# A change to a kernel

A Trainium2 kernel in raw Bass for eight cores. Each change is traced through the code before it is run; then its result is given, and at the end why.

## The inputs

From the reference program:

~~~python
kernel_name = 'mk_flamingo_gated_d4_seqx_r8_3bc8b9'
~~~

The reference program's inputs, by name, type and shape, before any split over the cores:

~~~text
x: float32 [16, 64, 512]
ctx_4096: float32 [16, 64, 512]
mask_1x1xSxS2_ff0: float32 [1, 1, 64, 64]
g_xattn: float32 [4]
g_ffn: float32 [4]
L0_xattn_Wq: float32 [512, 512]
L0_xattn_bq: float32 [512]
L0_xattn_Wk: float32 [512, 512]
L0_xattn_bk: float32 [512]
L0_xattn_Wv: float32 [512, 512]
L0_xattn_bv: float32 [512]
L0_ffn_router_w: float32 [8, 512]
L0_ffn_router_b: float32 [8]
L0_ffn_A: float32 [8, 16, 512]
L0_ffn_Bm: float32 [8, 512, 16]
L1_xattn_Wq: float32 [512, 512]
L1_xattn_Wk: float32 [512, 128]
L1_xattn_Wv: float32 [512, 128]
L1_xattn_Wo: float32 [512, 512]
L1_ffn_W: float32 [512, 512]
L1_ffn_bias: float32 [512]
L1_ffn_A: float32 [16, 16, 512]
L1_ffn_Bf: float32 [16, 512, 16]
L1_ffn_coeffs: float32 [16]
L1_ffn_scales: float32 [16]
L2_xattn_q_proj_w: float32 [4096, 512]
L2_xattn_k_proj_w: float32 [1024, 512]
L2_xattn_v_proj_w: float32 [1024, 512]
L2_xattn_o_proj_w: float32 [512, 4096]
L2_xattn_q_norm_w: float32 [128]
L2_xattn_k_norm_w: float32 [128]
L2_ffn_w_gate: float32 [1376, 512]
L2_ffn_w_up: float32 [1376, 512]
L2_ffn_w_down: float32 [512, 1376]
L3_xattn_Wq: float32 [1536, 512]
L3_xattn_Wk: float32 [384, 512]
L3_xattn_Wv: float32 [384, 512]
L3_xattn_Wo: float32 [512, 1536]
L3_ffn_w_gate_up: float32 [2752, 512]
L3_ffn_w_down: float32 [512, 1376]
~~~

## The kernel

This version passes the check below. Parts that the changes do not touch are left out, as marked.

~~~python
from contextlib import ExitStack
import numpy as np
import concourse.bass as bass
from concourse import mybir
F32 = mybir.dt.float32
F32R = mybir.dt.float32r
ALU = mybir.AluOpType
ACT = mybir.ActivationFunctionType
AX = mybir.AxisListType
CORES = 8
P = 128
B, S, D = 16, 64, 512
TOK = B * S
T = TOK // P
KC = D // P
HALF = TOK // 2
OWN_B = B // CORES
assert OWN_B * S == P and T == CORES
# ... lines 19 to 27 stand in the diff
F1_ER = 256
FF = 1376
FF_CUTS = [(0, 512), (512, 512), (1024, FF - 1024)]
FF_BLOCKS = -(-FF // P)
REP = 4
L2_KV, L2_HD = 8, 128
# ... lines 34 to 42 stand in the diff
    gate_up = [(f"{m}{c}", i, KC * n) for c, (_, n) in enumerate(FF_CUTS) for i, m in enumerate("gu")]
    down = [(f"d{c}", 2, -(-n // P) * D) for c, (_, n) in enumerate(FF_CUTS)]
    return gate_up + down
# ... lines 46 to 62 stand in the diff
    return sizes.get(name, PIECE)
# ... lines 64 to 74 left out
def carve(region, sizes, at=0):
    parts = {}
    for name, shape in sizes.items():
        n = int(np.prod(shape))
        part = region[:, at:at + n]
        if len(shape) > 1:
            axes = "abcd"[:len(shape)]
            part = part.rearrange(f"p ({' '.join(axes)}) -> p {' '.join(axes)}", **dict(zip(axes, shape)))
        parts[name] = part
        at += n
    return parts, at
class Ring:
    def __init__(self, psum, banks, ready, drained):
        self.psum, self.banks, self.ready, self.drained = psum, banks, ready, drained
        self.at, self.n = {}, 0
    def fill(self, pe, key):
        n, depth = self.n, len(self.banks)
        self.at[key] = n
        self.n += 1
        if n >= depth:
            pe.wait_ge(self.drained[n % depth], n // depth)
        return self.psum[:, self.banks[n % depth], :]
    def filled(self, eng, key):
        n = self.at[key]
        eng.wait_ge(self.ready, n + 1)
        return self.psum[:, self.banks[n % len(self.banks)], :]
    def bank(self, key):
        return self.psum[:, self.banks[self.at[key] % len(self.banks)], :]
    def out(self, key):
        return self.drained[self.at[key] % len(self.banks)]
    def copied(self, eng, key):
        n, depth = self.at[key], len(self.banks)
        eng.wait_ge(self.drained[n % depth], n // depth + 1)
def build(nc, x_d, ctx_d, l0w_d, stream_d, f2_d, params_d, consts_d, out):
    queue = plan_stream()
    pieces = [name for kind, name in queue if kind == "ring"]
    piece_at = {name: i for i, name in enumerate(pieces)}
# ... lines 112 to 118 stand in the diff
            return scope.enter_context(nc.sbuf_tensor(name, shape, dt))
        def sem(name):
            return top.enter_context(nc.semaphore(name))
        psum = top.enter_context(nc.psum_tensor("psum", [P, 8, 512], F32))
        X = sb("X", [P, D])
        xn = sb("xn", [P, 2, D])
        xT = sb("xT", [P, KC, P])
        ctx_own = sb("ctx_own", [P, KC, P])
        consts = sb("consts", [P, CONST_COLS])
        params = sb("params", [P, PARAM_COLS])
        ring = sb("ring", [P, RING, PIECE])
# ... lines 130 to 138 left out
        qk_norm = sb("qk_norm", [P, 1])
        abs_part = sb("abs_part", [P, 3, 3])
# ... lines 141 to 154 stand in the diff
        area_ar = sb("area_ar", [P, A_COLS], F32R)
        area_br = sb("area_br", [P, B_COLS], F32R)
        m, _ = carve(area_ar, {"ctx_hi": (KC, TOK), "ctx_lo": (KC, TOK), "xa_hi": (KC, HALF), "xa_lo": (KC, HALF),
# ... lines 158 to 165 stand in the diff
                                "l2_kss": (2, 4), "l2_kms": (2, 4), "l2_rk": (2, 4)})
        l2_k, l2_v, l2_vs, l2_kr, l2_sq, l2_kss, l2_kms, l2_rk = (m[n] for n in ("l2_k", "l2_v", "l2_vs", "l2_kr", "l2_sq", "l2_kss", "l2_kms", "l2_rk"))
        l1, a1 = carve(area_a, {"k": (2, P), "vt": (P,), "v": (OWN_B, 4, 2 * L1_HD), "q": (L1_REP, P), "d": (4, 2 * L1_REP, S),
                                "pt": (4, L1_REP, P), "o": (L1_REP, P), "xa": (2, P), "y": (D,),
# ... lines 170 to 178 stand in the diff
        m, a3 = carve(area_ar, {"hi": (FF_BLOCKS, P), "lo": (FF_BLOCKS, P), "x_hi": (KC, P), "x_lo": (KC, P)}, a2)
        ff.update(m)
# ... lines 181 to 187 stand in the diff
            return consts[:, at:at + n]
        def param(name):
            at, n = PARAM[name]
            return params[:, at:at + n]
        consts_in, params_in, own_in = sem("consts_in"), sem("params_in"), sem("own_in")
        x_in = [sem(f"x_in{i}") for i in range(2)]
# ... lines 194 to 208 stand in the diff
        l1_exp, l1_p_ready = sem("l1_exp"), sem("l1_p_ready")
        l2_squared, l2_meaned, l2_rq_ready, l2_shifted, l2_exp, l2_p_ready, l2_o_read = (sem(f"l2_{n}") for n in ("squared", "meaned", "rq_ready", "shifted", "exp", "p_ready", "o_read"))
        l3_xs_ready, l3_exp, l3_p_ready, l3_o_read = (sem(f"l3_{n}") for n in ("xs_ready", "exp", "p_ready", "o_read"))
        abs_ready, abs_row_ready, w_scaled = sem("abs_ready"), sem("abs_row_ready"), sem("w_scaled")
        rounded, f2_ready = sem("rounded"), sem("f2_ready")
        f2_x_hi, f2_h_hi, ff_d_read = sem("f2_x_hi"), sem("f2_h_hi"), sem("ff_d_read")
        dve_chain = sem("dve_chain")
        stored = sem("stored")
        gemm = Ring(psum, (0, 1), sem("gemm_ready"), [sem(f"gemm_drained{i}") for i in range(2)])
        turn = Ring(psum, (4, 5), sem("turn_ready"), [sem(f"turn_drained{i}") for i in range(2)])
        quad = Ring(psum, (2, 3, 6, 7), sem("quad_ready"), [sem(f"quad_drained{i}") for i in range(4)])
        last_read = {}
        f2_mats = [[i for i, (_, m, _) in enumerate(FF_PIECES) if m == k] for k in range(3)]
        def tile_rows(t):
            return X[:, :] if t == 0 else x_others[:, t - 1, :]
# ... lines 224 to 229 stand in the diff
            ident, ones, swap, pair = (const(n) for n in ("ident", "ones", "swap", "pair"))
            def product(dst, terms, first=True, last=True):
                for n, (lhs, rhs) in enumerate(terms):
                    mm = nc.tensor.matmul(dst, lhs, rhs, start=first and n == 0, stop=last and n == len(terms) - 1)
                return mm
            def split_terms(a, b):
# ... lines 236 to 243 stand in the diff
                for _ in range(n):
                    mm = nc.tensor.matmul(dst, ident, consts[:, 0:D], start=True, stop=True)
                return mm
# ... lines 247 to 253 stand in the diff
                        at = (2 * half + kc) * P
# ... lines 255 to 259 left out
            def l0_terms(hi, lo, w_hi, w_lo, kc, ht, half):
                w = tuple(a[:, kc, ht * P:(ht + 1) * P] for a in (w_hi, w_lo))
                x = tuple(a[:, kc, half * HALF:(half + 1) * HALF] for a in (hi, lo))
                return split_terms(w, x)
# ... lines 264 to 276 left out
            def l0_keys(ht, half):
                dst = gemm.fill(pe, ("l0k", ht, half))
                terms = [t for kc in range(KC) for t in l0_terms(ctx_hi, ctx_lo, wk_hi, wk_lo, kc, ht, half)]
                product(dst, terms).then_inc(gemm.ready, 1)
            def l0_turn(t):
                dst = turn.fill(pe, ("l0x", t))
                pe.wait_ge(xn_ready, t + 1)
# ... lines 284 to 299 stand in the diff
                        gemm.copied(pe, ("l0q", ht, t // 4))
                    for r in range(4):
                        part = slice(32 * r, 32 * r + 32)
                        for b in range(2):
                            tok = slice(t * P + b * S, t * P + (b + 1) * S)
# ... lines 305 to 311 stand in the diff
            for n, (ht, half) in enumerate([(2, 0), (2, 1), (3, 0), (3, 1)]):
# ... lines 313 to 320 left out
            l0_queries(1, 1)
# ... lines 322 to 366 stand in the diff
                pe.wait_ge(l2_ks_ready, half + 1)
# ... lines 368 to 398 stand in the diff
            w = weights("f0")
            dst = gemm.fill(pe, "f0y")
# ... lines 401 to 407 stand in the diff
            turned(2)
# ... lines 409 to 414 left out
            for r in range(L1_REP):
                for g in range(4):
                    part = slice(32 * g, 32 * g + 32)
                    for b in range(OWN_B):
                        tok = slice(b * S, (b + 1) * S)
# ... lines 420 to 425 stand in the diff
            l2_turn_keys(1)
# ... lines 427 to 543 left out
            def feed_forward(layer):
# ... lines 545 to 551 stand in the diff
                def done(name, ring_):
# ... lines 553 to 627 left out
        def _(sp):
# ... lines 629 to 635 left out
            sp.dma_start(params[:, :], params_d).then_inc(params_in, 16)
            sp.dma_start(x_others[:, 3:7, :], rows[:, 4:8, :]).then_inc(x_in[1], 16)
            for i in range(2):
                cols = slice(2 * i, 2 * i + 2)
                sp.dma_start(wq_in[:, cols, :], l0w_d[1, :, 2 * i * D:2 * (i + 1) * D].rearrange("p (k n) -> p k n", k=2)).then_inc(wq_in_sem[i], 16)
            sp.dma_start(ctx_own[:, :, :], ctx_d.rearrange("k p n -> p k n")[:, :, 0:P]).then_inc(own_in, 16)
            for kind, name in queue:
# ... lines 643 to 656 stand in the diff
        @block.gpsimd
        def _(pool):
# ... lines 659 to 669 left out
            root(1, 2, 2)
# ... lines 671 to 684 stand in the diff
                pool.wait_ge(l2_rk_ready, half + 1)
                k = l2_kr[:, half, :].rearrange("p (j d) -> p j d", j=4)
                nc.gpsimd.tensor_tensor(k, k, l2_rk[:, half, :].unsqueeze(2).to_broadcast([P, 4, L2_HD]), ALU.mult).then_inc(l2_ks_ready, 1)
# ... lines 688 to 700 left out
        def _(act):
            loads = 0
            def copy(dst, src, function=ACT.Copy, **kw):
                return nc.scalar.activation(dst, src, function, **kw)
            def evacuate(ring_, key, dst, src, function=ACT.Copy, **kw):
                copy(dst, src, function, **kw).then_inc(ring_.out(key), 1)
# ... lines 707 to 719 left out
            def l0_hi(t):
# ... lines 721 to 723 left out
                copy(l0_xt(t)[0], by_chunk(src)).then_inc(x_hi_done, 1)
            def l0_queries(ht, half):
# ... lines 726 to 735 stand in the diff
            l0_hi(2)
            l0_hi(3)
            for kc in range(KC):
                act.wait_ge(wq_in_sem[kc // 2], 16)
                copy(wq_hi[:, kc, :], wq_in[:, kc, :]).then_inc(wq_hi_done, 1)
            act.wait_ge(params_in, 16)
# ... lines 742 to 750 left out
# ... lines 751 to 830 stand in the diff
# ... lines 831 to 837 left out
# ... lines 838 to 847 stand in the diff
                    key = ("qt", layer, j)
                    evacuate(turn, key, a["q"][0:hd, j, :, :].rearrange("p h n -> p (h n)"), turn.filled(act, key)[0:hd, :])
                for j in range(groups):
                    if layer == 2:
# ... lines 852 to 854 left out
                        for h in range(REP):
                            ins = copy(a["sq"][:, h, :], src[:, h * hd:(h + 1) * hd], ACT.Square, accum_out=a["ss"][:, j, h:h + 1])
# ... lines 857 to 937 left out
        def _(dve):
            V = nc.vector
            steps = 0
            def mark(ins):
                nonlocal steps
                steps += 1
                ins.then_inc(dve_chain, 1)
            def settle():
                dve.wait_ge(dve_chain, steps)
            def link(ins):
                mark(ins)
                settle()
# ... lines 950 to 1024 left out
            l0_lo(6)
# ... lines 1026 to 1064 stand in the diff
            turn.copied(dve, "l0y")
# ... lines 1066 to 1068 left out
            V.tensor_copy(f0["h"], src[:, F0_E:F0_N]).then_inc(gemm.out("f0h"), 1)
# ... lines 1070 to 1120 left out
            def f2_scales():
                V.tensor_scalar(w_scale[:, :], turn.filled(dve, "abs")[:, 0:3], 1.0 / (FF * D), None, ALU.mult).then_inc(turn.out("abs"), 1)
# ... lines 1123 to 1125 left out
                link(V.tensor_tensor(gate[:, 1:2], w_scale[:, 0:1], w_scale[:, 1:2], ALU.mult))
# ... lines 1127 to 1133 stand in the diff
            def attention(layer, a, hd, groups, exp_done, p_ready):
# ... lines 1135 to 1191 left out
                        ins = V.tensor_tensor(ff["lo"][0:rows, blk, :], src[0:rows, i * P:(i + 1) * P], ff["hi"][0:rows, blk, :], ALU.subtract)
# ... lines 1193 to 1226 left out
    for c, (at, n) in enumerate(FF_CUTS):
# ... lines 1228 to 1232 left out
    part = {}
# ... lines 1234 to 1260 left out
    f2 = ff_layout(w["L2_ffn_w_gate"], w["L2_ffn_w_up"], w["L2_ffn_w_down"])
    f2 = np.concatenate([f2[n] for n, _, _ in FF_PIECES], 1)
    l0w = np.stack([cols(w["L0_xattn_Wk"].T), cols(w["L0_xattn_Wq"].T)])
    params = np.zeros((P, PARAM_COLS), np.float32)
    values = {"bv": w["L0_xattn_bv"], "f1_bias": w["L1_ffn_bias"], "mask": np.concatenate([w["mask_1x1xSxS2_ff0"].reshape(S, S)] * 2, 0),
              "router_b": w["L0_ffn_router_b"], "gates": np.concatenate([w["g_xattn"], w["g_ffn"]]),
              "bq": w["L0_xattn_bq"].reshape(KC, P).T, "bk": w["L0_xattn_bk"].reshape(KC, P).T,
              "q_norm": w["L2_xattn_q_norm_w"].reshape(P, 1), "k_norm": w["L2_xattn_k_norm_w"].reshape(P, 1),
              "coeffs": np.repeat(w["L1_ffn_coeffs"], F1_ER // 16).reshape(2, P).T,
              "scales": np.repeat(w["L1_ffn_scales"], F1_ER // 16).reshape(2, P).T}
    for name, a in values.items():
        at, n = PARAM[name]
# ... lines 1273 to 1279 left out
        at, n = CONST[name]
        consts[:, at:at + n] = a
    maps = []
    for core in range(CORES):
# ... lines 1284 to 1293 left out
    ins = [nc.dram_tensor(n, a.shape, mybir.dt.from_np(a.dtype), kind="ExternalInput").ap() for n, a in maps[0].items()]
# ... lines 1295 to 1298 left out
~~~

## The check

Each version is built for the chip and then run in the instruction-level simulator with its race detector on. The run must end, and the outputs must be finite and agree with the reference within bounds. A version can fail by a data race, a semaphore race, a deadlock, NaN or inf, wrong values, a read of memory that it has not written, or a refusal by the build. The simulator fills memory that was never written with NaN and refuses most reads of bytes that still belong to an earlier tile.

## Change 1, to the kernel above

~~~diff
--- before.py
+++ after.py
@@ -19,9 +19,8 @@
 EPS = 1e-5
 L0_H, L0_HD = 16, 32
 HT = L0_H // 4
-L0_PE_TILES = 5
-POOL_TILES = (6, 7)
-EXP_ORDER = (0, 1, 6, 2, 3, 7, 4, 5)
+PAIRS = L0_H // 2
+E_BUFS = 3
 F0_E, F0_R, F0_SCALING = 8, 16, 8.0 / 16
 F0_N = F0_E + P
 L1_KV, L1_REP, L1_HD = 8, 4, 16
@@ -34,9 +33,10 @@
 L3_KV, L3_HD = 4, 96
 L3_KVD = L3_KV * L3_HD
 PIECE = 2048
-RING = 4
+RING, RING_MORE = 4, 2
+SLOTS = RING + RING_MORE
 START_WARM = 4
-LN_WARM = {1: 2, 2: 5, 3: 5, 4: 4, 5: 4, 6: 3, 7: 4}
+LN_WARM = {1: 0, 2: 1, 3: 5, 4: 4, 5: 4, 6: 3, 7: 4}
 SOFTMAX_WARM = {2: (5, 1), 3: (2, 1)}
 MAGIC = 1.5 * 2.0 ** 23
 def ff_pieces():
@@ -46,17 +46,20 @@
 FF_PIECES = ff_pieces()
 FF_COLS = sum(n for _, _, n in FF_PIECES)
 def plan_stream():
-    f2 = [("f2", n) for n, _, _ in FF_PIECES]
     def pieces(*names):
         return [("ring", n) for n in names]
-    queue = pieces("l0v", "l1kv", "l2k0", "l2k1", "f0", "l2v0") + f2[:2] + pieces("l2v1", "l1q") + f2[2:5]
-    queue += pieces("l1o") + f2[5:7] + pieces("f1ab", "f1w") + f2[7:]
+    def f2(*names):
+        return [("f2", n) for n in names]
+    queue = pieces("l0v", "l1kv", "l2k0", "l2k1") + f2("g0", "u0", "g1", "g2") + pieces("f0", "l1q") + f2("u1", "d0", "d1")
+    queue += pieces("l2v0", "l2v1") + f2("u2", "d2") + pieces("l1o", "f1ab", "f1w")
     for layer, groups in ((2, L2_KV), (3, L3_KV)):
         if layer == 3:
             queue += pieces("l3kv0", "l3kv1")
         queue += pieces(*(f"l{layer}{m}{j}" for m in "qo" for j in range(groups)))
     return queue + pieces(*(f"f3{n}" for n, _, _ in FF_PIECES))
-F2_ABS = {"l1q": (0, 1), "l1s": (2, 3, 4), "l1": (5,), "f1": (6, 7, 8)}
+F2_HOME = {"u1": 0, "d0": 2048, "d1": 4096, "u2": 6144, "d2": 7552, "g0": 10240, "u0": 12288, "g1": 14336, "g2": 16384}
+F2_ABS = {"l0s0": ("g0",), "l0s1": ("u0",), "l0s2": ("g1",), "l0s3": ("g2",), "l1q": ("u1", "d0"), "exp1": ("d1",), "exp2": ("u2",), "l1": ("d2",)}
+F2_ABS_ORDER = [n for names in F2_ABS.values() for n in names]
 def piece_size(name):
     sizes = {"l1kv": 2 * KC * P, "f0": KC * F0_N + D} | {f"l3kv{i}": KC * L3_KVD for i in range(2)}
     sizes |= {f"l3q{j}": KC * REP * L3_HD for j in range(L3_KV)} | {f"f3{n}": size for n, _, size in FF_PIECES}
@@ -112,7 +115,7 @@
     f2_at = {}
     col = 0
     for name, m, n in FF_PIECES:
-        f2_at[name] = (len(f2_at), m, col, n)
+        f2_at[name] = (len(f2_at), m, F2_HOME[name], n, col)
         col += n
     with ExitStack() as top:
         def sb(name, shape, dt=F32, scope=top):
@@ -141,14 +144,15 @@
         abs_row = sb("abs_row", [P, 3])
         w_scale = sb("w_scale", [P, 3])
         w_inv = sb("w_inv", [P, 3])
-        l0_part = sb("l0_part", [P, T - L0_PE_TILES, S])
+        l0_m = sb("l0_m", [P, HT, S])
         l0_mx = sb("l0_mx", [P, S])
+        l0_mxb = sb("l0_mxb", [P, S])
+        l0_f = sb("l0_f", [P, HT - 1, S])
+        l0_part = sb("l0_part", [P, HT - 1, S])
+        l0_fs = sb("l0_fs", [P, HT - 1, S])
         l0_red = sb("l0_red", [P, S])
-        l0_mh = sb("l0_mh", [S, 2, S])
-        l0_mxb = sb("l0_mxb", [P, S])
-        l0_sum = sb("l0_sum", [P, S])
         l0_rs = sb("l0_rs", [P, S])
-        A_COLS, B_COLS = 20 * TOK, L0_H * T * S + HT * TOK + 2 * TOK + (T - 1) * D
+        A_COLS, B_COLS = 20 * TOK, 17 * TOK + TOK // 2
         with ExitStack() as s:
             area_a = sb("area_a", [P, A_COLS], F32, s)
             area_b = sb("area_b", [P, B_COLS], F32, s)
@@ -158,8 +162,18 @@
                                "wk_hi": (KC, D), "wk_lo": (KC, D), "wq_hi": (KC, D), "wq_lo": (KC, D)})
         ctx_hi, ctx_lo, xa_hi, xa_lo = m["ctx_hi"], m["ctx_lo"], m["xa_hi"], m["xa_lo"]
         wk_hi, wk_lo, wq_hi, wq_lo = m["wk_hi"], m["wk_lo"], m["wq_hi"], m["wq_lo"]
-        m, _ = carve(area_b, {"e": (L0_H, T, S), "k": (HT, TOK), "q": (2, TOK), "x": (T - 1, D)})
-        l0_e, l0_k, l0_q, x_others = m["e"], m["k"], m["q"], m["x"]
+        m, b0 = carve(area_b, {"k": (HT, TOK), "q": (2, TOK), "e": (E_BUFS, 2, T, S), "own": (L0_H, S)})
+        l0_k, l0_q, l0_e, l0_own = m["k"], m["q"], m["e"], m["own"]
+        m, _ = carve(area_b, {"x": (T - 1, D)}, 14 * TOK)
+        x_others = m["x"]
+        assert b0 <= F2_HOME["g0"]
+        m, a6 = carve(area_a, {"acc": (T, S), "add": (2, T, S)}, 12 * TOK)
+        l0_acc, l0_add = m["acc"], m["add"]
+        m, a7 = carve(area_a, {"abs": (PIECE,)}, 14 * TOK)
+        unread_abs = m["abs"]
+        m, a8 = carve(area_a, {"ring": (RING_MORE, PIECE)}, 16 * TOK)
+        ring_more = m["ring"]
+        assert a6 <= 14 * TOK and a8 <= A_COLS
         m, _ = carve(area_b, {"ctx": (KC, TOK), "wk": (KC, D), "wq": (KC, D)})
         ctx_in, wk_in, wq_in = m["ctx"], m["wk"], m["wq"]
         m, a0 = carve(area_a, {"l2_k": (L2_KV, P), "l2_v": (L2_KV, L2_HD), "l2_vs": (L2_KV, L2_HD), "l2_kr": (2, D), "l2_sq": (4, L2_HD),
@@ -170,9 +184,9 @@
                                 "mx": (4, 8), "sm": (4, 8), "rs": (4, 8)}, a0)
         f0, _ = carve(area_a, {"h": (P,), "logit": (F0_E,), "p": (F0_E,), "m": (1,), "beats": (F0_E, F0_E), "ties": (F0_E, F0_E),
                                "rank": (F0_E,), "w": (F0_E,), "hw": (P,), "t": (P,)}, a1)
-        l0o, _ = carve(area_a, {"v": (D,), "out": (D,)}, a1 + 1024)
+        l0o, a1o = carve(area_a, {"v": (D,), "out": (D,)}, a1)
+        assert a1o <= 12 * TOK
         l0_v, l0_out = l0o["v"], l0o["out"]
-        unread, _ = carve(area_a, {"abs": (PIECE,)}, a1 + 2048)
         l2, a5 = carve(area_a, {"q": (L2_KV, REP, P), "qs": (2, REP, L2_HD), "d": (2, REP, S), "pt": (2, 2, P), "o": (2, REP, P), "sq": (REP, L2_HD),
                                 "ss": (L2_KV, REP), "rms": (L2_KV, REP), "rq": (L2_KV, REP), "mx": (2, REP), "sm": (2, REP), "rs": (2, REP)}, a0)
         ff, a2 = carve(area_a, {"e": (2, D), "h": (3, D), "t": (FF_BLOCKS, P)}, a0)
@@ -181,7 +195,7 @@
         l3, a4 = carve(area_a, {"k": (L3_KV, OWN_B, 2, S), "kt": (2, L3_KVD), "v": (OWN_B, L3_KVD), "xs": (KC, P),
                                 "qs": (2, REP, L3_HD), "q": (L3_KV, REP, P), "d": (2, REP, P), "pt": (2, REP, P), "o": (2, REP, P),
                                 "mx": (2, REP), "sm": (2, REP), "rs": (2, REP)}, a0)
-        assert max(a3, a4, a5) <= A_COLS
+        assert max(a3, a4) <= 16 * TOK and a5 <= 14 * TOK
         f2_w, f2_t = area_b, area_br
         def const(name):
             at, n = CONST[name]
@@ -194,15 +208,15 @@
         ctx_in_sem = [sem(f"ctx_in{i}") for i in range(KC)]
         wk_in_sem = [sem(f"wk_in{i}") for i in range(KC)]
         wq_in_sem = [sem(f"wq_in{i}") for i in range(2)]
-        ring_in = [sem(f"ring_in{i}") for i in range(RING)]
+        ring_in = [sem(f"ring_in{i}") for i in range(SLOTS)]
         f2_in = [sem(f"f2_in{i}") for i in range(len(FF_PIECES))]
         wk_hi_done, wq_hi_done, ctx_hi_done = sem("wk_hi_done"), sem("wq_hi_done"), sem("ctx_hi_done")
         wk_ready, wq_ready, ctx_ready = sem("wk_ready"), sem("wq_ready"), sem("ctx_ready")
         exponent_ready, var_ready, rstd_ready, xn_ready, x_hi_done = (sem(n) for n in ("exponent_ready", "var_ready", "rstd_ready", "xn_ready", "x_hi_done"))
         tanh_ready, er_ready = sem("tanh_ready"), sem("er_ready")
-        mx_ready = sem("mx_ready")
-        shifted_dve, shifted_pool, l0_exp = sem("shifted_dve"), sem("shifted_pool"), sem("l0_exp")
-        l0_sum_ready, l0_p_ready = sem("l0_sum_ready"), sem("l0_p_ready")
+        l0_first_ready, l0_m_ready, mx_ready, l0_exp, l0_added, l0_own_ready = (sem(n) for n in ("l0_first_ready", "l0_m_ready", "mx_ready", "l0_exp", "l0_added", "l0_own_ready"))
+        l0_below_ready, l0_f_ready, l0_part_ready, l0_fs_ready, l0_p_ready = (sem(f"l0_{n}") for n in ("below_ready", "f_ready", "part_ready", "fs_ready", "p_ready"))
+        pool_chain = sem("pool_chain")
         f0_shifted, f0_exp, f0_hw_ready = sem("f0_shifted"), sem("f0_exp"), sem("f0_hw_ready")
         v_zeroed, zeroed, zeros_read = sem("v_zeroed"), sem("zeroed"), sem("zeros_read")
         l2_k_meaned, l2_rk_ready, l2_ks_ready, qk_ready = (sem(n) for n in ("l2_k_meaned", "l2_rk_ready", "l2_ks_ready", "qk_ready"))
@@ -224,6 +238,13 @@
         def l0_xt(t):
             hi, lo = (xa_hi, xa_lo) if t < T // 2 else (ctx_hi, ctx_lo)
             return tuple(a[:, :, t * P:(t + 1) * P] for a in (hi, lo))
+        def l0_score_ring(ht, r):
+            return quad if ht < HT - 1 else (turn, turn, gemm, gemm)[r]
+        def l2_v_ring(half):
+            return (quad, gemm)[half]
+        def slot(i):
+            n = i % SLOTS
+            return ring[:, n, :] if n < RING else ring_more[:, n - RING, :]
         block = top.enter_context(nc.Block())
         @block.tensor
         def _(pe):
@@ -236,8 +257,8 @@
                 return [(a[0], b[0]), (a[0], b[1]), (a[1], b[0])]
             def weights(name):
                 i = piece_at[name]
-                pe.wait_ge(ring_in[i % RING], 16 * (i // RING + 1))
-                return ring[:, i % RING, :]
+                pe.wait_ge(ring_in[i % SLOTS], 16 * (i // SLOTS + 1))
+                return slot(i)
             def read_by(name, ring_):
                 last_read[piece_at[name]] = (ring_.ready, ring_.n)
             def keep_warm(dst, n):
@@ -247,7 +268,7 @@
             def turn_x(i):
                 for half in range(2):
                     dst = turn.fill(pe, ("ln", i, half))
-                    if half == 0:
+                    if half == 0 and LN_WARM[i]:
                         keep_warm(dst, LN_WARM[i])
                     pe.wait_ge(xn_ready, T + 2 * (i - 1) + half + 1)
                     for kc in range(2):
@@ -284,16 +305,19 @@
                 for kc in range(KC):
                     mm = nc.tensor.transpose(dst[:, kc * P:(kc + 1) * P], xn[:, t % 2, kc * P:(kc + 1) * P], ident)
                 mm.then_inc(turn.ready, 1)
-            def l0_queries(ht, half):
+            def l0_queries(ht, half, chunks=range(KC)):
                 for t in range(half * T // 2, (half + 1) * T // 2):
                     turn.copied(pe, ("l0x", t))
                 pe.wait_ge(wq_ready, KC)
-                dst = gemm.fill(pe, ("l0q", ht, half))
+                key = ("l0q", ht, half)
+                dst = gemm.fill(pe, key) if chunks[0] == 0 else gemm.bank(key)
                 hi, lo = (ctx_hi, ctx_lo) if half else (xa_hi, xa_lo)
-                terms = [t for kc in range(KC) for t in l0_terms(hi, lo, wq_hi, wq_lo, kc, ht, half)]
-                product(dst, terms).then_inc(gemm.ready, 1)
+                terms = [t for kc in chunks for t in l0_terms(hi, lo, wq_hi, wq_lo, kc, ht, half)]
+                mm = product(dst, terms, chunks[0] == 0, chunks[-1] == KC - 1)
+                if chunks[-1] == KC - 1:
+                    mm.then_inc(gemm.ready, 1)
             def l0_scores(ht):
-                dst = [quad.fill(pe, ("l0s", ht, r)) for r in range(4)]
+                dst = [l0_score_ring(ht, r).fill(pe, ("l0s", ht, r)) for r in range(4)]
                 for t in range(T):
                     if t % 4 == 0:
                         (quad if ht < 2 else gemm).copied(pe, ("l0k", ht, t // 4))
@@ -305,7 +329,7 @@
                             mm = nc.tensor.matmul(dst[r][b * S:(b + 1) * S, t * S:(t + 1) * S], l0_k[part, ht, tok], l0_q[part, ht % 2, tok],
                                                   start=True, stop=True)
                         if t == T - 1:
-                            mm.then_inc(quad.ready, 1)
+                            mm.then_inc(l0_score_ring(ht, r).ready, 1)
             pe.wait_ge(consts_in, 16)
             l0_turn(0)
             l0_turn(1)
@@ -322,45 +346,46 @@
             l0_queries(2, 0)
             l0_scores(1)
             l0_queries(2, 1)
-            l0_queries(3, 0)
+            l0_queries(3, 0, range(0, 2))
             l0_scores(2)
+            l0_queries(3, 0, range(2, KC))
             l0_queries(3, 1)
             l0_scores(3)
             w = weights("l0v")
             pe.wait_ge(own_in, 16)
-            dst = gemm.fill(pe, "l0v")
-            product(dst, [(ctx_own[:, kc, :], w[:, kc * D:(kc + 1) * D]) for kc in range(KC)]).then_inc(gemm.ready, 1)
-            read_by("l0v", gemm)
-            dst = turn.fill(pe, "l0mx")
+            pe.wait_ge(params_in, 16)
+            dst = quad.fill(pe, "l0v")
+            product(dst, [(ctx_own[:, kc, :], w[:, kc * D:(kc + 1) * D]) for kc in range(KC)] + [(ident, param("bv"))]).then_inc(quad.ready, 1)
+            read_by("l0v", quad)
+            dst = quad.fill(pe, "l0ms")
             pe.wait_ge(mx_ready, 1)
-            nc.tensor.transpose(dst[0:S, 0:P], l0_mx[:, :], ident).then_inc(turn.ready, 1)
+            nc.tensor.matmul(dst[:, 0:S], swap, l0_mx[:, :], start=True, stop=True).then_inc(quad.ready, 1)
             w = weights("l1kv")
             dst = gemm.fill(pe, "l1kv")
             product(dst[:, 0:P], [(w[:, kc * P:(kc + 1) * P], ctx_own[:, kc, :]) for kc in range(KC)])
             product(dst[:, P:2 * P], [(ctx_own[:, kc, :], w[:, (KC + kc) * P:(KC + kc + 1) * P]) for kc in range(KC)]).then_inc(gemm.ready, 1)
             read_by("l1kv", gemm)
-            dst = turn.fill(pe, "l0mh")
-            turn.copied(pe, "l0mx")
-            nc.tensor.transpose(dst[:, 0:S], l0_mh[:, :, :].rearrange("q b k -> q (b k)"), ident[0:S, 0:S]).then_inc(turn.ready, 1)
-            dst = gemm.fill(pe, "l1vs")
-            gemm.copied(pe, "l1kv")
-            nc.tensor.matmul(dst[:, 0:P], swap, l1["vt"], start=True, stop=True).then_inc(gemm.ready, 1)
-            dst = turn.fill(pe, "l0sum")
-            by_pe = [t for t in EXP_ORDER[:L0_PE_TILES]]
-            for t in by_pe:
-                pe.wait_ge(l0_exp, EXP_ORDER.index(t) + 1)
-                for h in range(0, L0_H, 8):
-                    nc.tensor.matmul(dst.rearrange("p (h q) -> p h q", h=8), pair, l0_e[:, h:h + 8, t, :], start=(t == by_pe[0] and h == 0), stop=False)
-            pe.wait_ge(l0_sum_ready, 1)
-            nc.tensor.matmul(dst[:, 0:S], pair, l0_sum[:, :], start=False, stop=True).then_inc(turn.ready, 1)
-            def l2_rows(m, half):
+            dst = quad.fill(pe, "l0sum")
+            for r in range(4):
+                pe.wait_ge(l0_exp, PAIRS - 2 + r + 1)
+                p = PAIRS - 2 + r // 2
+                e = l0_e[:, p % E_BUFS, r % 2, :, :].rearrange("p t q -> p (t q)")
+                mm = nc.tensor.matmul(dst, pair, e, start=r == 0, stop=r == 3)
+                if r == 2:
+                    pe.wait_ge(l0_fs_ready, 1)
+                    nc.tensor.matmul(dst[:, 0:(HT - 1) * S], pair, l0_fs[:, :, :].rearrange("p g q -> p (g q)"), start=False, stop=False)
+            mm.then_inc(quad.ready, 1)
+            def l2_rows(ring_, m, half, chunks=range(KC)):
                 w = weights(f"l2{m}{half}")
-                dst = gemm.fill(pe, ("l2" + m, half))
-                product(dst, [(ctx_own[:, kc, :], w[:, kc * D:(kc + 1) * D]) for kc in range(KC)]).then_inc(gemm.ready, 1)
-                read_by(f"l2{m}{half}", gemm)
+                key = ("l2" + m, half)
+                dst = ring_.fill(pe, key) if chunks[0] == 0 else ring_.bank(key)
+                mm = product(dst, [(ctx_own[:, kc, :], w[:, kc * D:(kc + 1) * D]) for kc in chunks], chunks[0] == 0, chunks[-1] == KC - 1)
+                if chunks[-1] == KC - 1:
+                    mm.then_inc(ring_.ready, 1)
+                    read_by(f"l2{m}{half}", ring_)
             def l2_swap(half):
                 dst = gemm.fill(pe, ("l2vs", half))
-                gemm.copied(pe, ("l2v", half))
+                l2_v_ring(half).copied(pe, ("l2v", half))
                 nc.tensor.matmul(dst, swap, l2_v[:, 4 * half:4 * half + 4, :].rearrange("p j d -> p (j d)"), start=True, stop=True).then_inc(gemm.ready, 1)
             def l2_turn_keys(half):
                 dst = turn.fill(pe, ("l2kt", half))
@@ -368,31 +393,37 @@
                 for j in range(4):
                     mm = nc.tensor.transpose(dst[:, j * P:(j + 1) * P], l2_kr[:, half, j * L2_HD:(j + 1) * L2_HD], ident)
                 mm.then_inc(turn.ready, 1)
-            l2_rows("k", 0)
+            l2_rows(gemm, "k", 0, range(0, 2))
             dst = [quad.fill(pe, ("l0o", b)) for b in range(2)]
-            pe.wait_ge(l0_p_ready, 1)
-            gemm.copied(pe, "l0v")
+            quad.copied(pe, "l0v")
             for h in range(L0_H):
                 rows_h = slice(h % 4 * L0_HD, (h % 4 + 1) * L0_HD)
+                pe.wait_ge(l0_p_ready, max(1, h // 4))
                 for b in range(2):
                     part = slice(b * S, (b + 1) * S)
-                    mm = nc.tensor.matmul(dst[b][rows_h, h // 4 * S:(h // 4 + 1) * S], l0_v[part, h * L0_HD:(h + 1) * L0_HD], l0_e[part, h, 0, :],
+                    mm = nc.tensor.matmul(dst[b][rows_h, h // 4 * S:(h // 4 + 1) * S], l0_v[part, h * L0_HD:(h + 1) * L0_HD], l0_own[part, h, :],
                                           start=True, stop=True)
                     if h == L0_H - 1:
                         mm.then_inc(quad.ready, 1)
+            l2_rows(gemm, "k", 0, range(2, 3))
             dst = turn.fill(pe, "l0y")
             for b in range(2):
                 quad.copied(pe, ("l0o", b))
             for i in range(4):
                 mm = nc.tensor.transpose(dst[:, i * P:(i + 1) * P], l0_out[:, i * P:(i + 1) * P], ident)
             mm.then_inc(turn.ready, 1)
-            l2_rows("k", 1)
+            l2_rows(gemm, "k", 0, range(3, KC))
+            l2_rows(quad, "k", 1, range(0, 2))
+            dst = gemm.fill(pe, "l1vs")
+            gemm.copied(pe, "l1kv")
+            nc.tensor.matmul(dst[:, 0:P], swap, l1["vt"], start=True, stop=True).then_inc(gemm.ready, 1)
             turn_x(1)
             w = weights("f0")
             dst = gemm.fill(pe, "f0h")
             turned(1)
             product(dst[:, 0:F0_N], [(xT[:, kc, :], w[:, kc * F0_N:(kc + 1) * F0_N]) for kc in range(KC)]).then_inc(gemm.ready, 1)
-            l2_rows("v", 0)
+            l2_rows(quad, "k", 1, range(2, KC))
+            l2_rows(quad, "v", 0, range(0, 2))
             dst = turn.fill(pe, "f0t")
             pe.wait_ge(f0_hw_ready, 1)
             nc.tensor.transpose(dst[:, 0:P], f0["hw"], ident).then_inc(turn.ready, 1)
@@ -401,7 +432,7 @@
             turn.copied(pe, "f0t")
             nc.tensor.matmul(dst, f0["t"], w[:, KC * F0_N:KC * F0_N + D], start=True, stop=True).then_inc(gemm.ready, 1)
             read_by("f0", gemm)
-            l2_rows("v", 1)
+            l2_rows(quad, "v", 0, range(2, KC))
             turn_x(2)
             w = weights("l1q")
             dst = gemm.fill(pe, "l1q")
@@ -420,6 +451,7 @@
                         mm = nc.tensor.matmul(dst[g][tok, r * P:(r + 1) * P], l1["q"][part, r, tok], l1["k"][part, :, tok], start=True, stop=True)
                     if r == L1_REP - 1:
                         mm.then_inc(quad.ready, 1)
+            l2_rows(gemm, "v", 1)
             l2_swap(0)
             l2_swap(1)
             l2_turn_keys(0)
@@ -545,7 +577,7 @@
                 split = layer == 2
                 def matrix(name):
                     if split:
-                        i, _, at, n = f2_at[name]
+                        i, _, at, n, _ = f2_at[name]
                         pe.wait_ge(f2_ready, i + 1)
                         return f2_t[:, at:at + n]
                     return weights(f"f3{name}")
@@ -643,14 +675,20 @@
                 if kind == "ring":
                     i = piece_at[name]
                     n = piece_size(name)
-                    if i >= RING:
-                        sp.wait_ge(*last_read[i - RING])
-                    sp.dma_start(ring[:, i % RING, 0:n], stream_d[i, :, 0:n]).then_inc(ring_in[i % RING], 16)
+                    if i >= SLOTS:
+                        sp.wait_ge(*last_read[i - SLOTS])
+                    elif i >= RING:
+                        sp.wait_ge(gemm.ready, gemm.at[("l0q", HT - 1, 1)] + 1)
+                    sp.dma_start(slot(i)[:, 0:n], stream_d[i, :, 0:n]).then_inc(ring_in[i % SLOTS], 16)
                 else:
-                    i, _, at, n = f2_at[name]
-                    if i == 0:
-                        sp.wait_ge(quad.ready, quad.at[("l0o", 1)] + 1)
-                    sp.dma_start(f2_w[:, at:at + n], f2_d[:, at:at + n]).then_inc(f2_in[i], 16)
+                    i, _, at, n, col = f2_at[name]
+                    if name == "g1":
+                        sp.wait_ge(xn_ready, T)
+                    if name == "u1":
+                        sp.wait_ge(gemm.ready, gemm.at[("l0s", HT - 1, 3)] + 1)
+                    if name == "u2":
+                        sp.wait_ge(quad.ready, quad.at["l0sum"] + 1)
+                    sp.dma_start(f2_w[:, at:at + n], f2_d[:, col:col + n]).then_inc(f2_in[i], 16)
             gemm.copied(sp, ("fy", 3))
             sp.dma_start(out, X[:, :]).then_inc(stored, 16)
             sp.wait_ge(stored, 16)
@@ -671,14 +709,32 @@
             root(2, 4, 2)
             rest(wq_hi_done, wq_ready, wq_lo, wq_in, wq_hi)
             root(3, 6, 2)
+            adds = 0
+            def link(ins):
+                nonlocal adds
+                adds += 1
+                ins.then_inc(pool_chain, 1)
+                pool.wait_ge(pool_chain, adds)
+            def l0_total(ht):
+                for i in range(2):
+                    p = 2 * ht + i
+                    pool.wait_ge(l0_exp, p + 1)
+                    e = l0_e[:, p % E_BUFS, :, :, :]
+                    nc.gpsimd.tensor_tensor(l0_add[:, i, :, :], e[:, 0, :, :], e[:, 1, :, :], ALU.add).then_inc(l0_added, 1)
+                pool.wait_ge(l0_added, 2 * ht + 2)
+                both = l0_add[:, 0, :, :]
+                link(nc.gpsimd.tensor_tensor(both, both, l0_add[:, 1, :, :], ALU.add))
+                for n in (4, 2):
+                    link(nc.gpsimd.tensor_tensor(both[:, 0:n, :], both[:, 0:n, :], both[:, n:2 * n, :], ALU.add))
+                nc.gpsimd.tensor_tensor(l0_part[:, ht, :], both[:, 0, :], both[:, 1, :], ALU.add).then_inc(l0_part_ready, 1)
+                pool.wait_ge(l0_part_ready, ht + 1)
+            l0_total(0)
+            l0_total(1)
             gemm.filled(pool, ("l0q", HT - 1, 1))
             nc.gpsimd.memset(l1["v"], 0.0).then_inc(v_zeroed, 1)
-            turn.copied(pool, "l0mh")
-            for t in POOL_TILES:
-                e = l0_e[:, :, t, :]
-                nc.gpsimd.tensor_tensor(e, e, l0_mxb[:, :].unsqueeze(1).to_broadcast([P, L0_H, S]), ALU.subtract).then_inc(shifted_pool, 1)
+            l0_total(2)
             def l2_key_norm(half):
-                gemm.copied(pool, ("l2k", half))
+                (gemm, quad)[half].copied(pool, ("l2k", half))
                 nc.gpsimd.tensor_scalar(l2_kms[:, half, :], l2_kss[:, half, :], 1.0 / L2_HD, EPS, ALU.mult, ALU.add).then_inc(l2_k_meaned, 1)
                 pool.wait_ge(l2_k_meaned, half + 1)
                 nc.gpsimd.tensor_tensor(l2_rk[:, half, :], l2_kms[:, half, :], minus_half[:, :], ALU.pow).then_inc(l2_rk_ready, 1)
@@ -726,10 +782,36 @@
                 key = ("l0q", ht, half)
                 src = gemm.filled(act, key)
                 evacuate(gemm, key, l0_q[:, ht % 2, half * HALF:(half + 1) * HALF], src, ACT.Identity, bias=param("bq")[:, ht:ht + 1])
-            def l0_scores(ht):
+            def f2_abs(step):
+                for name in F2_ABS.get(step, ()):
+                    i, m, at, n, _ = f2_at[name]
+                    act.wait_ge(f2_in[i], 16)
+                    done = F2_ABS_ORDER.index(name)
+                    if done:
+                        act.wait_ge(abs_ready, done)
+                    k = f2_mats[m].index(i)
+                    copy(unread_abs[:, 0:n], f2_w[:, at:at + n], ACT.Abs, accum_out=abs_part[:, m, k:k + 1]).then_inc(abs_ready, 1)
+            def l0_first(ht):
+                src = l0_score_ring(ht, 0).filled(act, ("l0s", ht, 0))
+                if ht:
+                    act.wait_ge(l0_m_ready, ht)
+                copy(l0_acc.rearrange("p t q -> p (t q)"), src).then_inc(l0_first_ready, 1)
+                l0_score_ring(ht, 3).filled(act, ("l0s", ht, 3))
+                f2_abs(f"l0s{ht}")
+            def l0_exps(ht):
+                for p in (2 * ht, 2 * ht + 1):
+                    for r in (2 * p, 2 * p + 1):
+                        quad.copied(act, ("l0s", ht, r - 4 * ht))
+                    e = l0_e[:, p % E_BUFS, :, :, :]
+                    copy(l0_own[:, 2 * p:2 * p + 2, :], e[:, :, 0, :], ACT.Exp, scale=L0_HD ** -0.5).then_inc(l0_own_ready, 1)
+                    act.wait_ge(l0_own_ready, p + 1)
+                    copy(e, e, ACT.Exp, scale=L0_HD ** -0.5).then_inc(l0_exp, 1)
+            def l0_last_exps():
+                ht = HT - 1
                 for r in range(4):
-                    key = ("l0s", ht, r)
-                    evacuate(quad, key, l0_e[:, 4 * ht + r, :, :].rearrange("p t q -> p (t q)"), quad.filled(act, key))
+                    l0_score_ring(ht, r).copied(act, ("l0s", ht, r))
+                    e = l0_e[:, (2 * ht + r // 2) % E_BUFS, r % 2, :, :]
+                    copy(e, e, ACT.Exp, scale=L0_HD ** -0.5).then_inc(l0_exp, 1)
             act.wait_ge(exponent_ready, 1)
             l0_hi(0)
             l0_hi(1)
@@ -751,80 +833,76 @@
             l0_queries(1, 0)
             l0_hi(7)
             l0_queries(0, 1)
-            l0_scores(0)
+            l0_first(0)
             l0_queries(1, 1)
+            l0_exps(0)
             l0_queries(2, 0)
-            l0_scores(1)
+            l0_first(1)
             l0_queries(2, 1)
+            l0_exps(1)
+            l0_first(2)
             l0_queries(3, 0)
-            l0_scores(2)
             l0_queries(3, 1)
-            l0_scores(3)
+            l0_exps(2)
+            l0_first(3)
+            evacuate(quad, "l0v", l0_v, quad.filled(act, "l0v"))
+            act.wait_ge(l0_below_ready, 1)
+            copy(l0_f[:, :, :], l0_f[:, :, :], ACT.Exp, scale=L0_HD ** -0.5).then_inc(l0_f_ready, 1)
+            l0_last_exps()
             src = gemm.filled(act, "l1kv")
             for i in range(2):
                 copy(l1["k"][:, i, :], src[:, 0:P], scale=const("parity")[:, i:i + 1])
             evacuate(gemm, "l1kv", l1["vt"], src[:, P:2 * P])
-            for n, t in enumerate(EXP_ORDER):
-                if t in POOL_TILES:
-                    act.wait_ge(shifted_pool, POOL_TILES.index(t) + 1)
-                else:
-                    act.wait_ge(shifted_dve, [u for u in EXP_ORDER if u not in POOL_TILES].index(t) + 1)
-                e = l0_e[:, :, t, :]
-                copy(e, e, ACT.Exp, scale=L0_HD ** -0.5).then_inc(l0_exp, 1)
             def l2_keys(half):
                 key = ("l2k", half)
-                src = gemm.filled(act, key)
+                ring_ = (gemm, quad)[half]
+                src = ring_.filled(act, key)
                 if half:
                     gemm.copied(act, ("l2k", 0))
                 for j in range(4):
                     copy(l2_sq[:, j, :], src[:, j * L2_HD:(j + 1) * L2_HD], ACT.Square, accum_out=l2_kss[:, half, j:j + 1])
-                evacuate(gemm, key, l2_kr[:, half, :], src)
-            def l2_rows(key, dst, half):
-                evacuate(gemm, key, dst[:, 4 * half:4 * half + 4, :].rearrange("p j d -> p (j d)"), gemm.filled(act, key))
+                evacuate(ring_, key, l2_kr[:, half, :], src)
+            def l2_rows(ring_, key, dst, half):
+                evacuate(ring_, key, dst[:, 4 * half:4 * half + 4, :].rearrange("p j d -> p (j d)"), ring_.filled(act, key))
             def l2_turned_keys(half):
                 key = ("l2kt", half)
                 evacuate(turn, key, l2_k[:, 4 * half:4 * half + 4, :].rearrange("p j n -> p (j n)"), turn.filled(act, key), scale=qk_norm[:, 0:1])
             def turned(i):
                 for half in range(2):
                     evacuate(turn, ("ln", i, half), xT[:, 2 * half:2 * half + 2, :], ln_half(i, half))
-            act.wait_ge(v_zeroed, 1)
-            src = gemm.filled(act, "l1vs")
-            gemm.copied(act, "l1kv")
-            for b in range(OWN_B):
-                for i in range(2):
-                    part = slice(i * S, (i + 1) * S)
-                    rows = (l1["vt"] if i == b else src[:, 0:P])[part, :].rearrange("p (g i d) -> p g i d", g=4, i=2)[:, :, i, :]
-                    ins = copy(l1["v"][part, b, :, i * L1_HD:(i + 1) * L1_HD], rows)
-            ins.then_inc(gemm.out("l1vs"), 1)
-            l2_keys(0)
+            def l1_values():
+                act.wait_ge(v_zeroed, 1)
+                src = gemm.filled(act, "l1vs")
+                gemm.copied(act, "l1kv")
+                for b in range(OWN_B):
+                    for i in range(2):
+                        part = slice(i * S, (i + 1) * S)
+                        rows = (l1["vt"] if i == b else src[:, 0:P])[part, :].rearrange("p (g i d) -> p g i d", g=4, i=2)[:, :, i, :]
+                        ins = copy(l1["v"][part, b, :, i * L1_HD:(i + 1) * L1_HD], rows)
+                ins.then_inc(gemm.out("l1vs"), 1)
             for b in range(2):
                 src = quad.filled(act, ("l0o", b))[:, 0:4 * S].rearrange("p (i q) -> p i q", i=4)
                 evacuate(quad, ("l0o", b), l0_out.rearrange("p (i b q) -> p i b q", i=4, b=2)[:, :, b, :], src)
-            l2_keys(1)
+            l2_keys(0)
             turned(1)
+            l1_values()
             act.wait_ge(f0_shifted, 1)
             copy(f0["p"], f0["p"], ACT.Exp).then_inc(f0_exp, 1)
-            l2_rows(("l2v", 0), l2_v, 0)
+            l2_keys(1)
             evacuate(turn, "f0t", f0["t"], turn.filled(act, "f0t")[:, 0:P])
-            l2_rows(("l2v", 1), l2_v, 1)
+            l2_rows(quad, ("l2v", 0), l2_v, 0)
             turned(2)
-            def f2_abs(step):
-                for i in F2_ABS.get(step, ()):
-                    _, m, at, n = f2_at[FF_PIECES[i][0]]
-                    act.wait_ge(f2_in[i], 16)
-                    if i:
-                        act.wait_ge(abs_ready, i)
-                    k = f2_mats[m].index(i)
-                    copy(unread["abs"][:, 0:n], f2_w[:, at:at + n], ACT.Abs, accum_out=abs_part[:, m, k:k + 1]).then_inc(abs_ready, 1)
             f2_abs("l1q")
             evacuate(gemm, "l1q", l1["q"].rearrange("p r n -> p (r n)"), gemm.filled(act, "l1q"))
-            f2_abs("l1s")
             for g in range(4):
                 quad.copied(act, ("l1s", g))
                 d = l1["d"][:, g, :, :]
                 copy(d, d, ACT.Exp, scale=L1_HD ** -0.5).then_inc(l1_exp, 1)
-                if g % 2:
-                    l2_rows(("l2vs", g // 2), l2_vs, g // 2)
+                if g == 0:
+                    l2_rows(gemm, ("l2v", 1), l2_v, 1)
+                if g in (1, 2):
+                    l2_rows(gemm, ("l2vs", g - 1), l2_vs, g - 1)
+                f2_abs(f"exp{g}")
             act.wait_ge(qk_ready, 1)
             for half in range(2):
                 l2_turned_keys(half)
@@ -838,10 +916,9 @@
             copy(l1["xa"][:, 0, :], src[:, 0:P], scale=er_w[:, 0:1])
             evacuate(gemm, "f1a", l1["xa"][:, 1, :], src[:, P:2 * P], scale=er_w[:, 1:2])
             def f2_ternary(i):
-                _, _, at, n = f2_at[FF_PIECES[i][0]]
+                _, _, at, n, _ = f2_at[FF_PIECES[i][0]]
                 act.wait_ge(rounded, i + 1)
                 copy(f2_t[:, at:at + n], f2_w[:, at:at + n], bias=-MAGIC).then_inc(f2_ready, 1)
-            f2_abs("f1")
             turned(4)
             def attention(layer, a, hd, groups):
                 def turned_queries(j):
@@ -1026,39 +1103,46 @@
             l0_lo(7)
             dve.wait_ge(tanh_ready, 1)
             mark(V.tensor_scalar(gate[:, 0:1], tanh_g[:, 4:5], F0_SCALING, None, ALU.mult))
-            for ht in range(HT):
+            def l0_top(ht):
+                dve.wait_ge(l0_first_ready, ht + 1)
+                for r in range(1, 4):
+                    src = l0_score_ring(ht, r).filled(dve, ("l0s", ht, r)).rearrange("p (t q) -> p t q", t=T)
+                    link(V.tensor_tensor(l0_acc, src, l0_acc, ALU.max))
+                V.tensor_reduce(out=l0_m[:, ht, :], in_=l0_acc.rearrange("p t q -> p q t"), axis=AX.X, op=ALU.max).then_inc(l0_m_ready, 1)
+                dve.wait_ge(l0_m_ready, ht + 1)
+            def l0_shift(ht, m):
                 for r in range(4):
-                    quad.copied(dve, ("l0s", ht, r))
-                    src = l0_e[:, 4 * ht + r, :, :].rearrange("p t q -> p q t")
-                    if ht == r == 0:
-                        link(V.tensor_reduce(out=l0_mx[:, :], in_=src, axis=AX.X, op=ALU.max))
-                        continue
-                    link(V.tensor_reduce(out=l0_red[:, :], in_=src, axis=AX.X, op=ALU.max))
-                    ins = V.tensor_tensor(l0_mx[:, :], l0_mx[:, :], l0_red[:, :], ALU.max)
-                    if ht == r == 3:
-                        ins.then_inc(mx_ready, 1)
-                    else:
-                        link(ins)
-            V.tensor_tensor(l0_v, gemm.filled(dve, "l0v"), param("bv"), ALU.add).then_inc(gemm.out("l0v"), 1)
-            src = turn.filled(dve, "l0mx")[0:S, 0:P].rearrange("q (b k) -> q k b", b=2)
-            mark(V.tensor_reduce(out=l0_mh[:, 0, :], in_=src, axis=AX.X, op=ALU.max))
-            V.tensor_reduce(out=l0_mh[:, 1, :], in_=src, axis=AX.X, op=ALU.max).then_inc(turn.out("l0mx"), 1)
-            V.tensor_copy(l0_mxb[:, :], turn.filled(dve, "l0mh")[:, 0:S]).then_inc(turn.out("l0mh"), 1)
-            turn.copied(dve, "l0mh")
-            for t in EXP_ORDER:
-                if t not in POOL_TILES:
-                    e = l0_e[:, :, t, :]
-                    V.tensor_tensor(e, e, l0_mxb[:, :].unsqueeze(1).to_broadcast([P, L0_H, S]), ALU.subtract).then_inc(shifted_dve, 1)
-            for n in range(L0_PE_TILES, T):
-                dve.wait_ge(l0_exp, n + 1)
-                mark(V.tensor_reduce(out=l0_part[:, n - L0_PE_TILES, :], in_=l0_e[:, :, EXP_ORDER[n], :].rearrange("p h q -> p q h"), axis=AX.X, op=ALU.add))
-            settle()
-            V.tensor_reduce(out=l0_sum[:, :], in_=l0_part[:, :, :].rearrange("p c q -> p q c"), axis=AX.X, op=ALU.add).then_inc(l0_sum_ready, 1)
-            V.tensor_reduce(out=l0_red[:, :], in_=turn.filled(dve, "l0sum").rearrange("p (h q) -> p q h", h=8), axis=AX.X, op=ALU.add).then_inc(turn.out("l0sum"), 1)
-            turn.copied(dve, "l0sum")
+                    key = ("l0s", ht, r)
+                    p = 2 * ht + r // 2
+                    if p >= E_BUFS:
+                        dve.wait_ge(l0_added, p - E_BUFS + 1)
+                    src = l0_score_ring(ht, r).bank(key).rearrange("p (t q) -> p t q", t=T)
+                    ins = V.tensor_tensor(l0_e[:, p % E_BUFS, r % 2, :, :], src, m.unsqueeze(1).to_broadcast([P, T, S]), ALU.subtract)
+                    ins.then_inc(l0_score_ring(ht, r).out(key), 1)
+            for ht in range(HT - 1):
+                l0_top(ht)
+                l0_shift(ht, l0_m[:, ht, :])
+                if ht:
+                    link(V.tensor_tensor(l0_mx[:, :], l0_m[:, 0, :] if ht == 1 else l0_mx[:, :], l0_m[:, ht, :], ALU.max))
+            l0_top(HT - 1)
+            V.tensor_tensor(l0_mx[:, :], l0_mx[:, :], l0_m[:, HT - 1, :], ALU.max).then_inc(mx_ready, 1)
+            dve.wait_ge(mx_ready, 1)
+            V.tensor_tensor(l0_mxb[:, :], quad.filled(dve, "l0ms")[:, 0:S], l0_mx[:, :], ALU.max).then_inc(quad.out("l0ms"), 1)
+            quad.copied(dve, "l0ms")
+            V.tensor_tensor(l0_f[:, :, :], l0_m[:, 0:HT - 1, :], l0_mxb[:, :].unsqueeze(1).to_broadcast([P, HT - 1, S]), ALU.subtract).then_inc(l0_below_ready, 1)
+            l0_shift(HT - 1, l0_mxb[:, :])
+            dve.wait_ge(l0_f_ready, 1)
+            dve.wait_ge(l0_part_ready, HT - 1)
+            V.tensor_tensor(l0_fs[:, :, :], l0_f[:, :, :], l0_part[:, :, :], ALU.mult).then_inc(l0_fs_ready, 1)
+            e = l0_own[:, 0:4 * (HT - 1), :].rearrange("p (g r) q -> p g r q", r=4)
+            mark(V.tensor_tensor(e, e, l0_f[:, :, :].unsqueeze(2).to_broadcast([P, HT - 1, 4, S]), ALU.mult))
+            V.tensor_reduce(out=l0_red[:, :], in_=quad.filled(dve, "l0sum").rearrange("p (n q) -> p q n", n=8), axis=AX.X, op=ALU.add).then_inc(quad.out("l0sum"), 1)
+            quad.copied(dve, "l0sum")
             link(V.reciprocal(l0_rs[:, :], l0_red[:, :]))
-            e = l0_e[:, :, 0, :]
-            V.tensor_tensor(e, e, l0_rs[:, :].unsqueeze(1).to_broadcast([P, L0_H, S]), ALU.mult).then_inc(l0_p_ready, 1)
+            dve.wait_ge(l0_exp, PAIRS - 2 + 4)
+            last = (PAIRS - 2) % E_BUFS
+            for h, n, e in ((0, 8, l0_own[:, 0:8, :]), (8, 4, l0_own[:, 8:12, :]), (12, 4, l0_e[:, last:last + 2, :, 0, :].rearrange("p b r q -> p (b r) q"))):
+                V.tensor_tensor(l0_own[:, h:h + n, :], e, l0_rs[:, :].unsqueeze(1).to_broadcast([P, n, S]), ALU.mult).then_inc(l0_p_ready, 1)
             xv = X[:, :].rearrange("p (d h) -> p h d", h=L0_H)
             src = turn.filled(dve, "l0y").rearrange("p (h d) -> p h d", h=L0_H)
             V.scalar_tensor_tensor(out=xv, in0=src, scalar=tanh_g[:, 0:1], in1=xv, op0=ALU.mult, op1=ALU.add).then_inc(turn.out("l0y"), 1)
@@ -1127,7 +1211,7 @@
                 link(V.tensor_tensor(gate[:, 2:3], gate[:, 1:2], w_scale[:, 2:3], ALU.mult))
                 link(V.tensor_tensor(gate[:, 3:4], gate[:, 2:3], tanh_g[:, 6:7], ALU.mult))
             def f2_round(i):
-                _, m, at, n = f2_at[FF_PIECES[i][0]]
+                _, m, at, n, _ = f2_at[FF_PIECES[i][0]]
                 w = f2_w[:, at:at + n]
                 link(V.tensor_scalar(w, w, w_inv[:, m:m + 1], MAGIC, ALU.mult, ALU.add))
                 V.tensor_scalar(w, w, MAGIC - 1.0, MAGIC + 1.0, ALU.max, ALU.min).then_inc(rounded, 1)
~~~

### Trace

1. Hunks in order.
 - Constants: `PAIRS` = 8, `E_BUFS` = 3, and `SLOTS` = 6 ring slots, two of them in `area_a`.
 - Stream order, `F2_HOME`, `F2_ABS`: FFN-2 pieces get fixed homes in `area_b`.
 - Small buffers `l0_m`, `l0_f`, `l0_fs`. `area_b` is recarved as `k`, `q`, `e`, `own`, with `x` at 14*TOK. `area_a` gains `acc`, `add` and two ring slots, and `abs` moves to 14*TOK.
 - `l0o` moves onto `a1`. New semaphores, `l0_score_ring`, `slot`.
 - PE: split query and `l2_rows` groups, scores of `ht` 3 in turn/gemm banks, `l0ms` by swap, `l0sum` from pairs 6 and 7 plus `l0_fs`.
 - SP: new waits before `g1`, `u1`, `u2`.
 - Pool: `l0_total`. ACT: `l0_first`, `l0_exps`, `l0_last_exps`. DVE: `l0_top`, `l0_shift`, new normalisation.

2. Space. Old `B_COLS` is 8192+4096+2048+3584 = 17920, and 17.5*1024 is also 17920. The small tensors add 256+192+192 columns and lose 128+64, about 1.8 KB net. The full SBUF total cannot be formed from the printed lines. The assert on `a1o`: a0 = 4096+512+24 = 4632; `l1` is 6528+96, so a1 = 11256 and a1o = 12280, under 12288. `a5` is about 12430 and `a3` about 12440. All asserts hold, with 8 columns spare on the tightest.

3. `area_b` at the start. `ctx_in` is 0..4096, `wk_in` ..6144, `wq_in` ..8192. Now `l0_k` lies on `ctx_in`, `l0_q` on `wk_in`, `l0_e` (6144..9216) on `wq_in`. Can a key copy overwrite context not yet split? A key contraction covers all four chunks, so a finished bank needed every hi and lo chunk. Queries wait `wq_ready` for KC, so `e` is also safe. `g0` at 10240 starts exactly where `own` ends. `g1` and `g2` lie on `x`, and `sp.wait_ge(xn_ready, T)` puts them after all eight normalisations.

4. `area_a`. `acc` and `add` (12288..13824) lie on `wk_hi`, `unread_abs` on `wk_lo`. They need `l0_keys(3, 1)` to be over when scores(0) is ready. PE lines 313 to 320 are left out, so the order is not shown; PE matmuls complete in program order. Ring slots 4 and 5 lie on `wq_hi`/`wq_lo`, and the wait on `("l0q", HT - 1, 1)` closes them. `l0_v` at 11256 lies on `xa_lo`, whose last reader l0q(3,0) precedes l0v on PE. `f0` now overlaps `l0_v` and the head of `l0_out`, but `f0["h"]` is written after f0h, which PE issues after the l0y transposes.

5. `e` slots. Pairs 0, 1, 2 use slots 0, 1, 2 with no wait. Pair 3 waits `l0_added` 1, pair 4 waits 2, pair 5 waits 3, pair 6 waits 4 (pair 3, slot 0) and pair 7 waits 5 (pair 4, slot 1). Pool adds pair p after `l0_exp` p+1, and ACT runs `l0_exps(ht)` before `l0_first(ht + 1)`. No cycle appears. `l0_total(2)` sits behind the memset's wait on l0q(3,1), which PE reaches without pair 6.

6. Maximum and PSUM. `l0_top` takes one PSUM input and one SBUF input, which is legal. ACT reads bank r=0 and signals `l0_first_ready` before DVE enters; `l0_m_ready` guards the rewrite of `acc`. For `ht` 3 the four row tiles write banks 4, 5 and two gemm banks, all distinct. Is the rescaling right? exp(s-m_ht) times exp(m_ht-mxb) gives the wanted exponential, and `l0_part` times `l0_f` restores the sum.

7. Ring counts. Quad holds 4 keys and 12 scores, so l0v is n=16 (bank 2), l0ms 17 (bank 3), l0sum 18 (bank 6), l0o 19 and 20 (banks 7, 2), l2k1 21 (bank 3), l2v0 22 (bank 6). l2k1 needs l0ms drained and l2v0 needs l0sum drained; DVE does both. No same-ring fill falls inside a split group, so `read_by` records the right number. In l0sum, the `l0_fs` matmul is `start=False` on columns already written, so it adds, as the Trainium skill's PSUM page describes.

8. `l0_exp` reaches 6 after three `l0_exps`, then 10; DVE waits `PAIRS - 2 + 4` = 10. `l0_f_ready` comes before `l0_last_exps` on ACT, and `l0_fs_ready` needs three parts, so l0sum can finish.

9. `u1`, `d0`, `d1` fill 0..6144, over `k` and `q`. The wait on `("l0s", HT - 1, 3)` is met by the last score matmul, after which neither is read. Closed.

10. `u2` fills 6144..7552 and `d2` 7552..9088, both over `l0_e`. Slot 0 is 6144..7168 and slot 1 is 7168..8192. The guard is `sp.wait_ge(quad.ready, quad.at["l0sum"] + 1)`, that is quad.ready >= 19. It says that PE has read pairs 6 and 7. Who else reads those slots? With `last` = 6 % 3 = 0, DVE takes heads 12 to 15 from `l0_e[:, last:last + 2, :, 0, :]`, columns 6144..6208, 6656..6720, 7168..7232 and 7680..7744.

11. When does that read run? DVE first reduces `quad.filled(dve, "l0sum")`, which waits for the same quad.ready >= 19, then waits for the drain, takes the reciprocal, scales heads 0 to 7 and 8 to 11, and only then reads `l0_e`. So the read always follows the event that releases the DMA.

12. Does another SP wait cover it? Ahead of `u2` come l2v0, waiting on l0v's reader (quad.ready 17), and l2v1, waiting on l1kv's reader, which PE issues before l0sum. Neither follows `l0_p_ready`. The first SP wait that could is l1o's, after `d2`. `u2` meets the first three reads and the start of the fourth run, `d2` the rest of it. Nothing orders write and read. The removed guard on `("l0o", 1)` stood behind `l0_p_ready`, since PE waits for 3 before head 12.

13. Remaining places. `F2_ABS_ORDER` matches ACT's call order, so `abs_ready` counts agree. `l0_p_ready` waits of 1, 2, 3 match the three writes. The merge `(b r)` is regular, with steps 1024 and 512.

14. Weighing: no build refusal, deadlock or semaphore fault shows in the printed lines. The unordered pair in steps 10 to 12 exists on every schedule, whether or not the DMA's bytes land early enough to change values. The forecast is a data race on `l0_e` slots 0 and 1 between the `u2`/`d2` load and DVE's last scaling.

Verdict before the run: it fails with a data race (chance of passing: 4 in 100).

### Result

The version failed with a data race.

~~~text
RaceCondition: Single-core race (core 0)
READ(area_b) without proper synchronization with prior op WRITE(area_b) that updates f2_in5 to 16, but this READ only waited on f2_in5 >= 0. The prior op is SDMA packets on HWDGE queue of SP (qSPDynamicHW) engines 0,1,2,3,4,5,6,7,8,9,10,11,12,13,14,15 (#31 on engine 0).
Prior Instruction I-1756 :  SP DMACopy wait:S[quad_ready]>=19 out=[dt.float32@area_b_set+6144:[[17920, 128], [1, 1408]]] in=[dt.float32@f2_dram_set+9600:[[16640, 128], [1, 1408]]] queue=qSPDynamicHW mode=Copy oob_is_err=True cce_op=AluOpType.bypass single_packet=False ant_dge_precooked=True  update:S[f2_in5]+=16
Current Instruction I-2649 : DVE TensorTensor out=[dt.float32@area_b_set+9984:[[17920, 128], [1, 256]]] in=[dt.float32@area_b_set+6144:[[17920, 128], [512, 4], [1, 64]], dt.float32@l0_rs_set:[[64, 128], [0, 4], [1, 64]]] op=AluOpType.mult  update:S[l0_p_ready]++1
~~~

## Trying a fix

Steps 10 to 12 found this fault. I-1756 is the load of `u2` into `area_b` column 6144, guarded only by quad_ready>=19; I-2649 is DVE's third scaling, which reads columns from 6144 and raises `l0_p_ready` to 3. The repair must put the load after that read.

~~~diff
--- before.py
+++ after.py
@@ -688,5 +688,5 @@
                         sp.wait_ge(gemm.ready, gemm.at[("l0s", HT - 1, 3)] + 1)
                     if name == "u2":
-                        sp.wait_ge(quad.ready, quad.at["l0sum"] + 1)
+                        sp.wait_ge(l0_p_ready, 3)
                     sp.dma_start(f2_w[:, at:at + n], f2_d[:, col:col + n]).then_inc(f2_in[i], 16)
             gemm.copied(sp, ("fy", 3))
~~~

The third `l0_p_ready` increment completes the last printed read of `l0_e`. DVE has by then waited for `l0sum`, all three parts and `l0_exp` 10, so the PE, Pool and ACT uses are ordered too; `d2` follows on SP behind the same wait. Nothing that leads to count 3 needs `u2` or a later piece, so no wait cycle shows. The remaining risk is a second race in the reused areas behind left-out lines, which looks small. Chance of passing: 88 in 100.

The patched version passed the check.

The pass confirms that the new wait orders the `u2` load behind DVE's third scaling and opens no deadlock; the patched version was not run on a chip. The patch cures the fault and keeps the new stream order and homes. It gives up the overlap of both loads with DVE's normalisation: `d2`, queued behind `u2` on SP, waits too. No printed line shows another place to mend.

## Why change 1 failed

The deciding rule comes from the code and the message: a write must be ordered after every reader of its bytes, and another engine's reader counts. Before the change, `u2` and `d2` followed the wait on `("l0o", 1)`, whose matmuls waited for `l0_p_ready`. A chip is exposed: by the Trainium skill's overview page engines synchronise only through semaphores, so heads 12 to 15 could be scaled from FFN weights.

The trace in hindsight. The forecast was right, and steps 10 to 12 reached the reported pair.

Step 12 is false in "the first three reads and the start of the fourth run": `u2` ends at 6144 + 1408 = 7552, below the fourth run's start at 7680, so that run lies wholly in `d2` (7552 to 9087). The removed guard did stand behind `l0_p_ready`, but the reason given, "since PE waits for 3 before head 12", belongs to the new code: the earlier code had `pe.wait_ge(l0_p_ready, 1)`, met by its only increment.

Step 2 is false in "with 8 columns spare on the tightest": that is the margin of `a1o`, while `b0 <= F2_HOME["g0"]` (10240 on both sides) and `a8 <= A_COLS` (20480 on both sides) hold with none to spare.

Step 4 rests on left-out PE lines for the order of the key matmuls. The pass of the patched version shows that the check found no second fault there or in the other areas.

To carry over. When a buffer's reuse is moved earlier and its guard becomes another consumer's completion, list every reader of those columns on every engine, and require the guard to be ordered after each of them, including a late direct read of a slot by the engine that drains the guard's result.
